# A change to a kernel

A Trainium2 kernel in raw Bass. Each change is traced through the code before it is run; then its result is given, and at the end why.

## The inputs

From the reference program:

~~~python
kernel_name = 'mk_rec_standalone_d1_rec_r8_57d027'
_drawn_inputs = setup_inputs
def setup_inputs(seed: int=0):
    np.random.seed(seed)
    _w = jnp.asarray
    def _rec_inputs():
        import jax
        import jax.numpy as jnp
        _rk = jax.random.key(seed)
        r_interactions = jnp.stack([jax.random.randint(jax.random.fold_in(jax.random.fold_in(_rk, 1), 0), (512,), 1, 9997, jnp.int32), jax.random.randint(jax.random.fold_in(jax.random.fold_in(_rk, 1), 1), (512,), 7, 1250, jnp.int32)], axis=1)
        return r_interactions
    r_interactions = _rec_inputs()
    def _L0_rec_setup():
        import jax, jax.numpy as jnp
        import numpy as np
        NUM_USERS = 12500
        NUM_ITEMS = 1250
        USER_DIM = 32
        ITEM_DIM = 32
        H1 = 128
        H2 = 128
        BATCH = 512
        key = jax.random.key(seed)
        ks = jax.random.split(key, 10)
        interactions = jax.random.randint(ks[0], (BATCH, 2), 0, NUM_ITEMS, dtype=jnp.int64)
        users_emb_w = jax.random.normal(ks[1], (NUM_USERS, USER_DIM), dtype=jnp.float32)
        items_emb_w = jax.random.normal(ks[2], (NUM_ITEMS, ITEM_DIM), dtype=jnp.float32)
        d_in = USER_DIM + ITEM_DIM
        w1 = jax.random.normal(ks[3], (H1, d_in), dtype=jnp.float32) / np.sqrt(d_in)
        b1 = jnp.zeros((H1,), dtype=jnp.float32)
        w2 = jax.random.normal(ks[4], (H2, H1), dtype=jnp.float32) / np.sqrt(H1)
        b2 = jnp.zeros((H2,), dtype=jnp.float32)
        head_in = NUM_ITEMS + H2
        w_head = jax.random.normal(ks[5], (NUM_ITEMS, head_in), dtype=jnp.float32) / np.sqrt(head_in)
        b_head = jnp.zeros((NUM_ITEMS,), dtype=jnp.float32)
        return {'interactions': interactions, 'users_emb_w': users_emb_w, 'items_emb_w': items_emb_w, 'w1': w1, 'b1': b1, 'w2': w2, 'b2': b2, 'w_head': w_head, 'b_head': b_head}
    _L0_rec_all = _L0_rec_setup()
    _L0_rec_in = {k: v for k, v in _L0_rec_all.items() if k in ('users_emb_w', 'items_emb_w', 'w1', 'b1', 'w2', 'b2', 'w_head', 'b_head')}
    del _L0_rec_all
    return {'r_interactions': r_interactions, 'L0_rec_users_emb_w': _L0_rec_in['users_emb_w'], 'L0_rec_items_emb_w': _L0_rec_in['items_emb_w'], 'L0_rec_w1': _L0_rec_in['w1'], 'L0_rec_b1': _L0_rec_in['b1'], 'L0_rec_w2': _L0_rec_in['w2'], 'L0_rec_b2': _L0_rec_in['b2'], 'L0_rec_w_head': _L0_rec_in['w_head'], 'L0_rec_b_head': _L0_rec_in['b_head']}
def setup_inputs(seed=0):
    import zlib
    import numpy as np
    out = dict(_drawn_inputs(seed))
    spreads = {'L0_rec_b1': (0.0, 0.8), 'L0_rec_b2': (0.0, 0.762), 'L0_rec_b_head': (0.0, 0.1)}
    factors = {}
    for name, (base, spread) in spreads.items():
        noise = np.random.default_rng([zlib.crc32(name.encode()), seed]).standard_normal(out[name].shape)
        drawn = base * np.exp(spread * noise) if base else spread * noise
        out[name] = jnp.asarray(drawn.astype(out[name].dtype))
    for name, factor in factors.items():
        out[name] = (out[name] * factor).astype(out[name].dtype)
    return out
~~~

## The kernel

This version passes the check below.

~~~python
from contextlib import ExitStack
import concourse.bass as bass
from concourse import mybir
ALU = mybir.AluOpType
ACT = mybir.ActivationFunctionType
F32 = mybir.dt.float32
BF16 = mybir.dt.bfloat16
I32 = mybir.dt.int32
P = 128
BANK = 512
WITH_ROW = 1
WARM_UPS = 12
DMA = 16
BIAS_PARTS = 3
def rec_scores_kernel(nc: bass.Bass, interactions: bass.AP, users_emb: bass.AP, items_emb: bass.AP, item_rows: bass.AP,
                      mlp_weights: bass.AP, head_h: bass.AP, b_head: bass.AP, out: bass.AP):
    B = interactions.shape[0]
    T = B // P
    DU = users_emb.shape[1]
    N = head_h.shape[1]
    DI = items_emb.shape[1]
    D = DU + DI
    H = head_h.shape[0]
    BP = b_head.shape[0]
    BC = b_head.shape[1]
    NB = -(-N // BANK)
    cols = [(c * BANK, min(N, (c + 1) * BANK)) for c in range(NB)]
    assert B % P == 0 and H == P and BP * BC == N
    with ExitStack() as ctx:
        def sb(name, shape, dt=F32):
            return ctx.enter_context(nc.sbuf_tensor(name, shape, dt))
        def psum(name, shape):
            return ctx.enter_context(nc.psum_tensor(name, shape, F32))
        def sem(name):
            return ctx.enter_context(nc.semaphore(name))
        index = sb("index", [P, T, 2], I32)
        rows = sb("rows", [P, T, D + N])
        scores = rows[:, :, D:D + N]
        early_emb = sb("early_emb", [P, T, D])
        probs = sb("probs", [P, T, N])
        mlp_w = sb("mlp_w", [P, 2 * H + 2])
        w1T = mlp_w[0:D, 0:H]
        w2T = mlp_w[:, H:2 * H]
        b1 = mlp_w[:, 2 * H:2 * H + 1]
        b2 = mlp_w[:, 2 * H + 1:2 * H + 2]
        head_w = sb("head_w", [H, N])
        bias_raw = sb("bias_raw", [BP, BC])
        bias_rest = sb("bias_rest", [BP, 2, BC])
        bias_part = sb("bias_part", [BP, BIAS_PARTS, BC], BF16)
        bias_rows = sb("bias_rows", [BIAS_PARTS, N], BF16)
        ones = sb("ones", [BIAS_PARTS, P], BF16)
        ident = sb("ident", [P, P])
        warm = sb("warm", [P, 1])
        embT = sb("embT", [D, 2, P])
        h1 = sb("h1", [H, 2, P])
        h2 = sb("h2", [H, 2, P])
        mlp_ps = psum("mlp_ps", [P, 2, BANK])
        score_ps = psum("score_ps", [P, 2 * NB, BANK])
        emb = [rows[:, t, 0:D] if t == WITH_ROW else early_emb[:, t, :] for t in range(T)]
        index_in = sem("index_in")
        weights_in = sem("weights_in")
        head_in = sem("head_in")
        bias_in = sem("bias_in")
        bias_rows_in = [sem(f"bias_rows_in{k}") for k in range(BIAS_PARTS)]
        users_in = [sem(f"users_in{t}") for t in range(T)]
        items_in = [sem(f"items_in{t}") for t in range(T)]
        rows_in = [sem(f"rows_in{t}") for t in range(T)]
        items_in[WITH_ROW] = rows_in[WITH_ROW]
        ident_step = sem("ident_step")
        ones_set = sem("ones_set")
        bias_step = sem("bias_step")
        turned = sem("turned")
        embT_set = sem("embT_set")
        layer1 = sem("layer1")
        h1_set = sem("h1_set")
        layer2 = sem("layer2")
        h2_set = sem("h2_set")
        scored = sem("scored")
        added = sem("added")
        probs_set = sem("probs_set")
        stored = sem("stored")
        out_rows = out.rearrange("(p t) n -> p t n", t=T)
        block = ctx.enter_context(nc.Block())
        @block.sync
        def _(sp):
            sp.dma_start(index[:, :, :], interactions.rearrange("(p t) k -> p t k", t=T)).then_inc(index_in, DMA)
            sp.dma_start(mlp_w[:, :], mlp_weights).then_inc(weights_in, DMA)
            for k in range(BIAS_PARTS):
                sp.wait_ge(bias_step, 1 + 2 * k)
                sp.dma_start(bias_rows[k:k + 1, :], bias_part[:, k, :]).then_inc(bias_rows_in[k], DMA)
            for t in range(T):
                for c, (a, b) in enumerate(cols):
                    sp.wait_ge(probs_set, NB * t + c + 1)
                    sp.dma_start(out_rows[:, t, a:b], probs[:, t, a:b]).then_inc(stored, DMA)
            sp.wait_ge(stored, DMA * T * NB)
        @block.gpsimd
        def _(pool):
            pool.memset(ident[:, :], 0.0).then_inc(ident_step, 1)
            pool.wait_ge(ident_step, 1)
            pool.affine_select(out=ident[:, :], in_=ident[:, :], compare_op=ALU.not_equal, fill=1.0,
                               base=0, pattern=[[-1, P]], channel_multiplier=1).then_inc(ident_step, 1)
            pool.wait_ge(index_in, DMA)
            def gather(out, table, t, which, landed):
                pool.indirect_dma_start(
                    out=out, out_offset=None, in_=table,
                    in_offset=bass.IndirectOffsetOnAxis(ap=index[:, t, which:which + 1], axis=0)).then_inc(landed, DMA)
            def users(t):
                gather(emb[t][:, 0:DU], users_emb, t, 0, users_in[t])
            def items(t):
                gather(emb[t][:, DU:D], items_emb, t, 1, items_in[t])
            def whole_rows(t):
                gather(rows[:, t, DU:D + N], item_rows, t, 1, rows_in[t])
            users(0)
            items(0)
            whole_rows(1)
            users(1)
            whole_rows(0)
            for t in range(2, T):
                users(t)
                items(t)
                whole_rows(t)
        @block.tensor
        def _(pe):
            def turn(t):
                pe.wait_ge(users_in[t], DMA)
                pe.wait_ge(items_in[t], DMA)
                pe.transpose(mlp_ps[0:D, t % 2, 0:P], emb[t], ident[:, :]).then_inc(turned, 1)
            def first(t):
                pe.wait_ge(embT_set, t + 1)
                pe.matmul(mlp_ps[:, t % 2, 0:P], w1T, embT[:, t % 2, :], start=True, stop=True).then_inc(layer1, 1)
            def second(t):
                pe.wait_ge(h1_set, t + 1)
                pe.matmul(mlp_ps[:, t % 2, 0:P], w2T, h1[:, t % 2, :], start=True, stop=True).then_inc(layer2, 1)
            def bias(t, c):
                a, b = cols[c]
                if t >= 2:
                    pe.wait_ge(added, NB * (t - 2) + c + 1)
                pe.matmul(score_ps[:, NB * (t % 2) + c, 0:b - a], ones[:, :], bias_rows[:, a:b],
                          start=True, stop=False)
            def score(t, c):
                a, b = cols[c]
                if c == 0:
                    pe.wait_ge(h2_set, t + 1)
                pe.matmul(score_ps[:, NB * (t % 2) + c, 0:b - a], h2[:, t % 2, :], head_w[:, a:b],
                          start=False, stop=True).then_inc(scored, 1)
            def keep_warm(n):
                for _ in range(n):
                    pe.matmul(score_ps[:, 2 * NB - 1, 0:P], ident[:, :], ident[:, :], start=True, stop=True)
            pe.wait_ge(ident_step, 2)
            keep_warm(WARM_UPS)
            pe.wait_ge(weights_in, DMA)
            turn(0)
            keep_warm(1)
            pe.wait_ge(ones_set, 1)
            for k in range(BIAS_PARTS):
                pe.wait_ge(bias_rows_in[k], DMA)
            bias(0, 0)
            bias(0, 1)
            first(0)
            keep_warm(2)
            bias(0, 2)
            bias(1, 0)
            second(0)
            keep_warm(2)
            bias(1, 1)
            bias(1, 2)
            turn(1)
            pe.wait_ge(head_in, DMA)
            for t in range(T):
                if t >= 2:
                    bias(t, 0)
                score(t, 0)
                if t + 1 < T:
                    first(t + 1)
                if t >= 2:
                    bias(t, 1)
                score(t, 1)
                if t + 1 < T:
                    second(t + 1)
                if t >= 2:
                    bias(t, 2)
                score(t, 2)
                if t + 2 < T:
                    turn(t + 2)
        @block.vector
        def _(dve):
            dve.memset(ones[:, :], 1.0).then_inc(ones_set, 1)
            dve.wait_ge(bias_in, DMA)
            rest = bias_raw[:, :]
            for k in range(BIAS_PARTS):
                dve.tensor_copy(bias_part[:, k, :], rest).then_inc(bias_step, 1)
                if k < BIAS_PARTS - 1:
                    dve.wait_ge(bias_step, 2 * k + 1)
                    dve.tensor_tensor(bias_rest[:, k, :], rest, bias_part[:, k, :], ALU.subtract).then_inc(bias_step, 1)
                    dve.wait_ge(bias_step, 2 * k + 2)
                    rest = bias_rest[:, k, :]
            def relu1(t):
                dve.wait_ge(layer1, t + 1)
                dve.tensor_scalar(h1[:, t % 2, :], mlp_ps[:, t % 2, 0:P], b1, 0.0, ALU.add, ALU.max).then_inc(h1_set, 1)
            def add(t, c):
                a, b = cols[c]
                dve.wait_ge(scored, NB * t + c + 1)
                dve.tensor_tensor(scores[:, t, a:b], score_ps[:, NB * (t % 2) + c, 0:b - a],
                                  scores[:, t, a:b], ALU.add).then_inc(added, 1)
            dve.wait_ge(weights_in, DMA)
            relu1(0)
            for t in range(T):
                if t + 1 < T:
                    relu1(t + 1)
                dve.wait_ge(rows_in[t], DMA)
                for c in range(NB):
                    add(t, c)
        @block.scalar
        def _(act):
            act.dma_start(bias_raw[:, :], b_head).then_inc(bias_in, DMA)
            act.dma_start(head_w[:, :], head_h).then_inc(head_in, DMA)
            act.wait_ge(ident_step, 2)
            act.activation(warm[:, :], ident[:, 0:1], ACT.Sigmoid)
            def copy_embT(t):
                act.wait_ge(turned, t + 1)
                act.activation(embT[:, t % 2, :], mlp_ps[0:D, t % 2, 0:P], ACT.Copy).then_inc(embT_set, 1)
            def relu2(t):
                act.wait_ge(layer2, t + 1)
                act.activation(h2[:, t % 2, :], mlp_ps[:, t % 2, 0:P], ACT.Relu, bias=b2).then_inc(h2_set, 1)
            def sigmoid(t, c):
                a, b = cols[c]
                act.wait_ge(added, NB * t + c + 1)
                act.activation(probs[:, t, a:b], scores[:, t, a:b], ACT.Sigmoid).then_inc(probs_set, 1)
            act.wait_ge(weights_in, DMA)
            copy_embT(0)
            relu2(0)
            copy_embT(1)
            for t in range(T):
                if t + 1 < T:
                    relu2(t + 1)
                if t + 2 < T:
                    copy_embT(t + 2)
                for c in range(NB):
                    sigmoid(t, c)
def kernel(r_interactions, L0_rec_users_emb_w, L0_rec_items_emb_w, L0_rec_w1, L0_rec_b1, L0_rec_w2, L0_rec_b2,
           L0_rec_w_head, L0_rec_b_head):
    import numpy as np
    import concourse.bacc as bacc
    from concourse.bass_utils import run_bass_kernel_spmd
    n_items = L0_rec_items_emb_w.shape[0]
    hidden, d_in = L0_rec_w1.shape
    headT = np.ascontiguousarray(np.transpose(L0_rec_w_head))
    item_rows = np.concatenate([L0_rec_items_emb_w, headT[0:n_items]], axis=1)
    mlp_weights = np.zeros((hidden, 2 * hidden + 2), dtype=L0_rec_w1.dtype)
    mlp_weights[0:d_in, 0:hidden] = np.transpose(L0_rec_w1)
    mlp_weights[:, hidden:2 * hidden] = np.transpose(L0_rec_w2)
    mlp_weights[:, 2 * hidden] = L0_rec_b1
    mlp_weights[:, 2 * hidden + 1] = L0_rec_b2
    spread = max(p for p in range(1, 129) if n_items % p == 0)
    arrays = {
        "interactions": np.ascontiguousarray(r_interactions),
        "users_emb": np.ascontiguousarray(L0_rec_users_emb_w),
        "items_emb": np.ascontiguousarray(L0_rec_items_emb_w),
        "item_rows": np.ascontiguousarray(item_rows),
        "mlp_weights": mlp_weights,
        "head_h": np.ascontiguousarray(headT[n_items:]),
        "b_head": np.ascontiguousarray(np.reshape(L0_rec_b_head, (spread, n_items // spread))),
    }
    nc = bacc.Bacc("TRN2", target_bir_lowering=False, num_devices=1)
    args = [nc.dram_tensor(name, a.shape, mybir.dt.from_np(a.dtype), kind="ExternalInput").ap()
            for name, a in arrays.items()]
    out = nc.dram_tensor("item_probs", (r_interactions.shape[0], n_items), F32, kind="ExternalOutput").ap()
    rec_scores_kernel(nc, *args, out)
    ran = run_bass_kernel_spmd(nc, [arrays], core_ids=[0])
    return ran.results[0]["item_probs"]
~~~

## The check

Each version is built for the chip and then run in the instruction-level simulator with its race detector on. The run must end, and the outputs must be finite and agree with the reference within bounds. A version can fail by a data race, a semaphore race, a deadlock, NaN or inf, wrong values, a read of memory that it has not written, or a refusal by the build. The simulator fills memory that was never written with NaN and refuses most reads of bytes that still belong to an earlier tile.

## Change 1, to the kernel above

~~~diff
--- before.py
+++ after.py
@@ -9,6 +9,7 @@
 P = 128
 BANK = 512
 WITH_ROW = 1
+SCORE_BANKS = 7
 WARM_UPS = 12
 DMA = 16
 BIAS_PARTS = 3
@@ -23,8 +24,11 @@
     H = head_h.shape[0]
     BP = b_head.shape[0]
     BC = b_head.shape[1]
-    NB = -(-N // BANK)
-    cols = [(c * BANK, min(N, (c + 1) * BANK)) for c in range(NB)]
+    whole = [(a, min(N, a + BANK)) for a in range(0, N, BANK)]
+    cuts = [0, 400, 800, 1050, N]
+    cols = [whole] * (T - 1) + [list(zip(cuts[:-1], cuts[1:]))]
+    start = [len(whole) * t for t in range(T)]
+    chunks = start[-1] + len(cols[-1])
     assert B % P == 0 and H == P and BP * BC == N
     with ExitStack() as ctx:
         def sb(name, shape, dt=F32):
@@ -54,8 +58,8 @@
         embT = sb("embT", [D, 2, P])
         h1 = sb("h1", [H, 2, P])
         h2 = sb("h2", [H, 2, P])
-        mlp_ps = psum("mlp_ps", [P, 2, BANK])
-        score_ps = psum("score_ps", [P, 2 * NB, BANK])
+        mlp_ps = psum("mlp_ps", [P, BANK])
+        score_ps = psum("score_ps", [P, SCORE_BANKS, BANK])
         emb = [rows[:, t, 0:D] if t == WITH_ROW else early_emb[:, t, :] for t in range(T)]
         index_in = sem("index_in")
         weights_in = sem("weights_in")
@@ -89,10 +93,10 @@
                 sp.wait_ge(bias_step, 1 + 2 * k)
                 sp.dma_start(bias_rows[k:k + 1, :], bias_part[:, k, :]).then_inc(bias_rows_in[k], DMA)
             for t in range(T):
-                for c, (a, b) in enumerate(cols):
-                    sp.wait_ge(probs_set, NB * t + c + 1)
+                for c, (a, b) in enumerate(cols[t]):
+                    sp.wait_ge(probs_set, start[t] + c + 1)
                     sp.dma_start(out_rows[:, t, a:b], probs[:, t, a:b]).then_inc(stored, DMA)
-            sp.wait_ge(stored, DMA * T * NB)
+            sp.wait_ge(stored, DMA * chunks)
         @block.gpsimd
         def _(pool):
             pool.memset(ident[:, :], 0.0).then_inc(ident_step, 1)
@@ -124,28 +128,29 @@
             def turn(t):
                 pe.wait_ge(users_in[t], DMA)
                 pe.wait_ge(items_in[t], DMA)
-                pe.transpose(mlp_ps[0:D, t % 2, 0:P], emb[t], ident[:, :]).then_inc(turned, 1)
+                pe.transpose(mlp_ps[0:D, 0:P], emb[t], ident[:, :]).then_inc(turned, 1)
             def first(t):
                 pe.wait_ge(embT_set, t + 1)
-                pe.matmul(mlp_ps[:, t % 2, 0:P], w1T, embT[:, t % 2, :], start=True, stop=True).then_inc(layer1, 1)
+                pe.matmul(mlp_ps[:, 0:P], w1T, embT[:, t % 2, :], start=True, stop=True).then_inc(layer1, 1)
             def second(t):
                 pe.wait_ge(h1_set, t + 1)
-                pe.matmul(mlp_ps[:, t % 2, 0:P], w2T, h1[:, t % 2, :], start=True, stop=True).then_inc(layer2, 1)
+                pe.matmul(mlp_ps[:, 0:P], w2T, h1[:, t % 2, :], start=True, stop=True).then_inc(layer2, 1)
             def bias(t, c):
-                a, b = cols[c]
-                if t >= 2:
-                    pe.wait_ge(added, NB * (t - 2) + c + 1)
-                pe.matmul(score_ps[:, NB * (t % 2) + c, 0:b - a], ones[:, :], bias_rows[:, a:b],
+                a, b = cols[t][c]
+                n = start[t] + c
+                if n >= SCORE_BANKS:
+                    pe.wait_ge(added, n - SCORE_BANKS + 1)
+                pe.matmul(score_ps[:, n % SCORE_BANKS, 0:b - a], ones[:, :], bias_rows[:, a:b],
                           start=True, stop=False)
             def score(t, c):
-                a, b = cols[c]
+                a, b = cols[t][c]
                 if c == 0:
                     pe.wait_ge(h2_set, t + 1)
-                pe.matmul(score_ps[:, NB * (t % 2) + c, 0:b - a], h2[:, t % 2, :], head_w[:, a:b],
+                pe.matmul(score_ps[:, (start[t] + c) % SCORE_BANKS, 0:b - a], h2[:, t % 2, :], head_w[:, a:b],
                           start=False, stop=True).then_inc(scored, 1)
             def keep_warm(n):
                 for _ in range(n):
-                    pe.matmul(score_ps[:, 2 * NB - 1, 0:P], ident[:, :], ident[:, :], start=True, stop=True)
+                    pe.matmul(score_ps[:, SCORE_BANKS - 1, 0:P], ident[:, :], ident[:, :], start=True, stop=True)
             pe.wait_ge(ident_step, 2)
             keep_warm(WARM_UPS)
             pe.wait_ge(weights_in, DMA)
@@ -164,22 +169,18 @@
             keep_warm(2)
             bias(1, 1)
             bias(1, 2)
+            bias(2, 0)
             turn(1)
             pe.wait_ge(head_in, DMA)
             for t in range(T):
-                if t >= 2:
-                    bias(t, 0)
-                score(t, 0)
-                if t + 1 < T:
-                    first(t + 1)
-                if t >= 2:
-                    bias(t, 1)
-                score(t, 1)
-                if t + 1 < T:
-                    second(t + 1)
-                if t >= 2:
-                    bias(t, 2)
-                score(t, 2)
+                for c in range(len(cols[t])):
+                    if start[t] + c >= SCORE_BANKS:
+                        bias(t, c)
+                    score(t, c)
+                    if c == 0 and t + 1 < T:
+                        first(t + 1)
+                    if c == 1 and t + 1 < T:
+                        second(t + 1)
                 if t + 2 < T:
                     turn(t + 2)
         @block.vector
@@ -196,11 +197,11 @@
                     rest = bias_rest[:, k, :]
             def relu1(t):
                 dve.wait_ge(layer1, t + 1)
-                dve.tensor_scalar(h1[:, t % 2, :], mlp_ps[:, t % 2, 0:P], b1, 0.0, ALU.add, ALU.max).then_inc(h1_set, 1)
+                dve.tensor_scalar(h1[:, t % 2, :], mlp_ps[:, 0:P], b1, 0.0, ALU.add, ALU.max).then_inc(h1_set, 1)
             def add(t, c):
-                a, b = cols[c]
-                dve.wait_ge(scored, NB * t + c + 1)
-                dve.tensor_tensor(scores[:, t, a:b], score_ps[:, NB * (t % 2) + c, 0:b - a],
+                a, b = cols[t][c]
+                dve.wait_ge(scored, start[t] + c + 1)
+                dve.tensor_tensor(scores[:, t, a:b], score_ps[:, (start[t] + c) % SCORE_BANKS, 0:b - a],
                                   scores[:, t, a:b], ALU.add).then_inc(added, 1)
             dve.wait_ge(weights_in, DMA)
             relu1(0)
@@ -208,7 +209,7 @@
                 if t + 1 < T:
                     relu1(t + 1)
                 dve.wait_ge(rows_in[t], DMA)
-                for c in range(NB):
+                for c in range(len(cols[t])):
                     add(t, c)
         @block.scalar
         def _(act):
@@ -218,13 +219,13 @@
             act.activation(warm[:, :], ident[:, 0:1], ACT.Sigmoid)
             def copy_embT(t):
                 act.wait_ge(turned, t + 1)
-                act.activation(embT[:, t % 2, :], mlp_ps[0:D, t % 2, 0:P], ACT.Copy).then_inc(embT_set, 1)
+                act.activation(embT[:, t % 2, :], mlp_ps[0:D, 0:P], ACT.Copy).then_inc(embT_set, 1)
             def relu2(t):
                 act.wait_ge(layer2, t + 1)
-                act.activation(h2[:, t % 2, :], mlp_ps[:, t % 2, 0:P], ACT.Relu, bias=b2).then_inc(h2_set, 1)
+                act.activation(h2[:, t % 2, :], mlp_ps[:, 0:P], ACT.Relu, bias=b2).then_inc(h2_set, 1)
             def sigmoid(t, c):
-                a, b = cols[c]
-                act.wait_ge(added, NB * t + c + 1)
+                a, b = cols[t][c]
+                act.wait_ge(added, start[t] + c + 1)
                 act.activation(probs[:, t, a:b], scores[:, t, a:b], ACT.Sigmoid).then_inc(probs_set, 1)
             act.wait_ge(weights_in, DMA)
             copy_embT(0)
@@ -235,7 +236,7 @@
                     relu2(t + 1)
                 if t + 2 < T:
                     copy_embT(t + 2)
-                for c in range(NB):
+                for c in range(len(cols[t])):
                     sigmoid(t, c)
 def kernel(r_interactions, L0_rec_users_emb_w, L0_rec_items_emb_w, L0_rec_w1, L0_rec_b1, L0_rec_w2, L0_rec_b2,
            L0_rec_w_head, L0_rec_b_head):
~~~

### Trace

1. The hunks, in order:
   - `SCORE_BANKS = 7` is added.
   - `cols` becomes a list per tile: three tiles of `whole`, the last cut at 0, 400, 800, 1050, N. `start` and `chunks` replace `NB` arithmetic.
   - `mlp_ps` loses its middle dimension of 2. `score_ps` goes from 2*NB to 7 banks.
   - SP stores wait `start[t] + c + 1`, and the final wait is `DMA * chunks`.
   - PE: `turn`, `first`, `second` all write `mlp_ps[..., 0:P]`. `bias` and `score` use slot n % 7, and `keep_warm` writes slot 6.
   - PE prologue adds `bias(2, 0)`, and the main loop is regrouped.
   - DVE `relu1` and `add`, and ACT `copy_embT`, `relu2` and `sigmoid`, follow the new indices and counts.

2. Shapes. B = 512, T = 4, N = 1250, D = 64. `whole` is (0,512), (512,1024), (1024,1250). `start` = [0, 3, 6, 9], `cols[3]` has 4 entries, `chunks` = 13. The last cuts have widths 400, 400, 250, 200, all within 512 fp32. PSUM: `mlp_ps` takes 1 bank and `score_ps` 7, so 8 banks of 2 KiB, exactly the 16 KiB per partition. Each slot is one bank. The space closes.

3. Counts. `scored`, `added` and `probs_set` each get one increment per chunk, in the order n = 0 to 12. First store waits 1, a middle one (2,1) waits 8, the last (3,3) waits 13. The final `stored` wait is 16 * 13 = 208, matching 13 stores. Every column of every row is stored once.

4. Do the score slots get reused early? Slots 0..5 are written by bias(0,0)..bias(1,2), and slot 6 by `bias(2, 0)`, n = 6, which is below 7 and takes no wait. n = 7 (2,1) uses slot 0 and waits `added` >= 1, the add of n = 0. n = 9 (3,0) uses slot 2 and waits 3. n = 12 uses slot 5 and waits 6. Each wait covers the DVE read of that slot, and DVE is the only reader. The reuse is closed.

5. Does `keep_warm` damage an open group in slot 6? All `keep_warm` calls come before `bias(2, 0)` on PE; the last is `keep_warm(2)` after `second(0)`. Matmuls complete in program order, and the bias matmul has start=True, which clears the bits. In the loop, `if start[t] + c >= SCORE_BANKS` skips n = 6, so its bias is issued once, and score(2,0) accumulates onto it. Closed by the order.

6. Is there a cycle? PE: score(0,0) waits `h2_set` 1, which needs only second(0) and relu2(0). first(1) waits `embT_set` 2: ACT runs relu2(0), then copy_embT(1), and turn(1) precedes. second(1) waits `h1_set` 2, from relu1(1), which DVE runs before any add. At t = 1, second(2) waits `h1_set` 3; DVE reaches relu1(2) after adds of tile 0, all of which were scored. At t = 2, bias n = 7 waits `added` 1, and at t = 3 n = 12 waits 6; both adds depend on earlier scores. ACT relu2(3) follows tile 1's sigmoids and has its producer second(3) in PE's t = 2 body. No cycle appears.

7. Now the single MLP bank. PE writes it in the order turn(0), first(0), second(0), turn(1), first(1), second(1), turn(2), and so on. Each write needs the previous content to have been read.
   - first(0) over turn(0): `pe.wait_ge(embT_set, 1)` covers copy_embT(0).
   - second(0) over first(0): `pe.wait_ge(h1_set, 1)` covers relu1(0).
   - turn(1) over second(0): the reader is relu2(0), `act.activation(h2[:, t % 2, :], mlp_ps[:, 0:P], ACT.Relu, bias=b2).then_inc(h2_set, 1)`. The cover would be `h2_set` >= 1.

8. Does PE wait on `h2_set` before turn(1)? Between second(0) and turn(1) stand keep_warm(2), bias(1,1), bias(1,2), bias(2,0), none with a wait, since n = 4, 5, 6 are below 7. `turn` itself waits only `users_in[t]` and `items_in[t]`. Those are raised by gathers on the Pool queue, which wait only for `index_in` and never for ACT. The first `h2_set` wait is in score(0,0), after turn(1). So nothing orders the transpose's write of partitions 0..63 of `mlp_ps` after relu2(0)'s read of the same bytes. Before the change turn(1) wrote bank 1 while relu2(0) read bank 0. The two now share bank and quadrants.

9. Might another chain cover it by way of DVE or SP? The semaphores PE has seen are `h1_set` 1, `embT_set` 1, `ones_set` 1, `ident_step` 2, the bias rows, weights and gather completions. None follows relu2(0), which itself waits `layer2` 1 from second(0). The suspicion holds.

10. Later trips. turn(2), issued after score(0,2), overwrites second(1)'s result. PE has waited `h2_set` only to 1, and relu2(1) gives 2, so it is unordered too. turn(3) after score(1,2) has `h2_set` seen at 2, while relu2(2) gives 3: the same. By contrast first(1) over turn(1) waits `embT_set` 2, and ACT's FIFO puts relu2(0) before copy_embT(1), so that place closes.

11. The Trainium skill's PSUM page also says that a TensorE write and a ScalarE access of one bank and quadrant at the same time is a collision error, so even disjoint timing luck is all that separates the two. If the transpose did land first, h2 of tile 0 would hold embeddings and scores would be wrong, but the unordered pair itself is present on every schedule.

12. Weighing: space, counts, slot rotation and progress all close. The fault is the write by turn(t + 1) against the read by relu2(t) in the single `mlp_ps` bank, three times over. With the race detector on, the forecast is a data race, met first at turn(1) or turn(2); wrong values would be only a consequence of it.

Verdict before the run: it fails with a data race (chance of passing: 3 in 100).

### Result

The version failed with a data race.

~~~text
PsumBankConflict: PSUM bank conflict (core 0): Activation READ(mlp_ps) and the earlier PE WRITE(mlp_ps) both use PSUM bank 0, partitions 0-31, and nothing orders them: the earlier instruction is PE instruction #28 and engine Activation is only synchronized with PE instructions through #22.
Prior Instruction I-169 :  PE Matmult wait:S[rows_in1]>=16 out=[dt.float32@mlp_ps_set:[[512, 64], [1, 128]]] in=[dt.float32@ident_set:[[128, 128], [1, 128]], dt.float32@rows_set+1314:[[5256, 128], [1, 64]]] start_tensor_calc=True stop_tensor_calc=True is_transpose=True tile_size=(128, 64) tile_position=(0, 0)  update:S[turned]++1
Current Instruction I-280 : ACT Activation wait:S[layer2]>=1 out=[dt.float32@h2_set:[[256, 128], [1, 128]]] in=[dt.float32@mlp_ps_set:[[512, 128], [1, 128]], dt.float32@mlp_w_set+257:[[258, 128], [1, 1]], 1, 0] func=ActivationFunctionType.Relu  update:S[h2_set]++1
~~~

## Trying a fix

Step 8 found this pair, and step 10 its later trips. PE #28, I-169, is turn(1); I-280 is relu2(0), whose `layer2` wait reaches PE #22, second(0), five matmuls before #28. Each turn(t) after the first needs `h2_set` >= t, so the wait belongs in `turn`.

~~~diff
--- before.py
+++ after.py
@@ -127,4 +127,6 @@
         def _(pe):
             def turn(t):
+                if t >= 1:
+                    pe.wait_ge(h2_set, t)
                 pe.wait_ge(users_in[t], DMA)
                 pe.wait_ge(items_in[t], DMA)
~~~

turn(1), turn(2) and turn(3) now follow relu2(0), relu2(1) and relu2(2). The new risk is a cycle. second(t - 1) always precedes turn(t) on PE, and ACT issues relu2(t - 1) before copy_embT(t). Before relu2(2), ACT needs only tile 0's adds, whose scores PE issued earlier, so no cycle forms. The other handovers in the bank have waits, and counts and space do not change. A second hidden conflict is unlikely. Chance of passing: 95 in 100.

The patched version passed the check.

The run confirms that `pe.wait_ge(h2_set, t)` closes the race and makes no cycle; the patched version was not run on a chip. It cures the fault, giving up only the overlap of `turn(t)` with `relu2(t - 1)`. "five matmuls before #28": five stand between, so #22 is six before. "needs only tile 0's adds": `copy_embT(2)` also waits `turned` 3.

## Why change 1 failed

The deciding rule is that a PSUM write needs a wait that follows another engine's last read of the old contents; code and message show none. Before the change, `turn(2)` and `turn(3)` came after the `h2_set` waits for 1 and 2 in `score`, which covered the bank they reused. By the Trainium skill's PSUM page a colliding read mostly gets wrong data, so a chip run could end with the error and wrong values (not run there).

The trace in hindsight. Step 8 decided it. Recounted: 13 chunks, 208 for `stored`, slot waits 1, 3 and 6, and `h2_set` seen at 1 and 2 before `turn(2)` and `turn(3)` in the failing version. The result settles what step 12 left open between `turn(1)` and `turn(2)`: the reported pair is at `turn(1)`. The two later pairs of step 10 were not reached by the message; the patched version orders them by the same wait. Its pass also agrees with the slot rotation and the order of `bias(2, 0)` after the warm-ups, which it keeps, and with the four uneven pieces of the last tile.

To carry over. When two alternating buffers, such as PSUM banks, are folded into one, list every read of the old contents and find the wait that puts it before the next write. A wait that came in time for the buffer two tiles back can come too late for the one just before.
